# A change to a kernel

A Trainium2 kernel in raw Bass. Each change is traced through the code before it is run; then its result is given, and at the end why.

## The kernel

This version passes the check below. Parts that the changes do not touch are left out, as marked.

~~~python
from contextlib import ExitStack
import numpy as np
import concourse.bass as bass
from concourse import mybir
F32 = mybir.dt.float32
BF16 = mybir.dt.bfloat16
I32 = mybir.dt.int32
U32 = mybir.dt.uint32
ALU = mybir.AluOpType
ACT = mybir.ActivationFunctionType
AX = mybir.AxisListType
P = 128
NB = 16
D = 256
KC = D // P
NH = 16
LN_EPS = 1e-5
class Chain:
    def __init__(self, eng, sem, per, first=0):
        self.eng, self.sem, self.per, self.first = eng, sem, per, first
    def start(self, rnd):
        self.base, self.n = self.first + rnd * self.per, 0
    def link(self, ins):
        self.n += 1
        ins.then_inc(self.sem, 1)
        self.eng.wait_ge(self.sem, self.base + self.n)
    def end(self):
        assert self.n == self.per, (self.n, self.per)
class Loads:
# ... lines 30 to 39 left out
    def fetch(self, eng):
        for k, src in self.sources.items():
            eng.dma_start(self.tiles[k][:], src).then_inc(self.sem, 16)
# ... lines 43 to 58 left out
def rounds(eng, front, back):
    front(0)
    front(1)
    back(0)
    with eng.Fori(2, NB) as b:
# ... lines 64 to 78 stand in the diff
    with eng.Fori(1, n) as i:
        body(i)
def stage_semaphores(nc, ctx, prefix):
# ... lines 82 to 90 left out
def count(value):
    return max(value, 0) if isinstance(value, int) else value
def bcast(ap, n):
    return ap.unsqueeze(2).to_broadcast([ap.shape[0], ap.shape[1], n])
def layer_norm_stats(nc, link, r, stats, mv, ve, fence):
    link(nc.vector.bn_stats(stats[:, :], r))
    nc.vector.sem_inc(fence, 1)
    link(nc.vector.bn_aggr(mv[:, :], stats[:, :]))
    return nc.vector.tensor_scalar(ve[:, :], mv[:, 1:2], LN_EPS, None, ALU.add)
class ZeroRows:
# ... lines 101 to 104 left out
    def fetch(self, eng):
        for i in range(self.n):
            eng.dma_start(self.dram[i], self.rows).then_inc(self.sem, 16)
class Sorted:
# ... lines 109 to 122 left out
    def mark(self, nc, link, iota, idxf):
# ... lines 124 to 126 left out
        with nc.allow_low_precision(reason="the sums are 0 or 1"):
            link(nc.vector.tensor_reduce(self.mask[:, 4:4 + NB, :], self.oh.rearrange("p k b e -> p b e k"), AX.X, ALU.add))
# ... lines 129 to 137 left out
    def place(self, nc, link, ps_rank, ps_count):
        E, K, cum = self.E, self.K, self.cum
        link(nc.vector.tensor_scalar(self.tiles[:], ps_count, 1.0 / P, (P - 1) / P - (P - 1) / (2 * P), ALU.mult, ALU.add))
        link(nc.vector.tensor_scalar(cum[0][:, 8:8 + E], self.tiles[:], NEAREST, NEAREST, ALU.add, ALU.subtract))
# ... lines 142 to 144 left out
        link(nc.vector.tensor_tensor(self.base[:], self.upto, self.tiles[:], ALU.subtract))
# ... lines 146 to 149 left out
        link(nc.vector.tensor_reduce(self.slot.rearrange("p k b -> p (k b)"), self.slots.rearrange("p k b e -> p (k b) e"), AX.X, ALU.add))
        return nc.vector.tensor_copy(self.slot_u[:], self.slot[:])
    def experts(self, nc, link, number):
# ... lines 153 to 155 left out
        link(nc.vector.tensor_reduce(self.expf[:], self.past[:], AX.X, ALU.add))
# ... lines 157 to 161 left out
def mx_scales(nc, link, v, amax, scale, inv):
    link(nc.vector.tensor_reduce(amax, v, AX.X, ALU.max, apply_absolute_value=True))
# ... lines 164 to 166 left out
def mx_round(nc, link, v, m):
# ... lines 168 to 171 left out
    return nc.vector.tensor_tensor(v, v, m, ALU.subtract)
WG, WROWS, BL = 12, 4, 32
def attention_stage(nc, g, name, w, biases, causal, to_conv, ahead, mxw=None):
    HD = D // NH
    X, ident = g["X"], g["ident"]
    with ExitStack() as ctx:
        sb = lambda n, s, dt=F32: ctx.enter_context(nc.sbuf_tensor(f"{name}_{n}", s, dt))
        sem = stage_semaphores(nc, ctx, name)
# ... lines 180 to 186 stand in the diff
        kM = sb("kM", [P, KC, 2, P])
        vz = [sb(f"vz_{u}", [P, NH, 2 * HD]) for u in range(2)]
        if causal:
# ... lines 190 to 193 left out
        probT = sb("probT", [P, NH, P])
        rec, spread, one = sb("rec", [P, NH]), sb("spread", [P, NH, HD]), sb("one", [P, 1])
        recT = sb("recT", [P, KC, P])
# ... lines 197 to 203 stand in the diff
        ps_xv = ps("ps_xv", [P, 2, D])
        ps_pT = ps("ps_pT", [P, 4, P])
        pT_bank = (ps_pT, ps_qk.rearrange("p i c s -> p (i c) s"))
        ps_o = ps("ps_o", [P, 2, KC, P])
        ps_y = ps_o.rearrange("p a c s -> p a (c s)")
# ... lines 209 to 213 left out
        rec_ready, spread_ready, rT_done, rT_in, y_done, y_read = sem("rec_ready"), sem("spread_ready"), sem("rT_done"), sem("rT_in"), sem("y_done"), sem("y_read")
        ve_ready, rstd_ready, xn_ready, x_out = sem("ve_ready"), sem("rstd_ready"), sem("xn_ready"), sem("x_out")
        nT_done, nT_in, zeros_set = sem("nT_done"), sem("nT_in"), sem("zeros_set")
# ... lines 217 to 222 stand in the diff
            wv = [sb(f"wv{u}", [P, NBL, BL]) for u in range(2)]
            wm, wamax = sb("wm", [P, NBL, BL]), sb("wamax", [P, NBL])
            wscale, winv = ([sb(f"{n}{u}", [P, NBL]) for u in range(2)] for n in ("wscale", "winv"))
# ... lines 226 to 228 left out
        with nc.Block() as block:
            @block.sync
            def _(sp):
                def row(b):
                    sp.wait_ge(xT_done, b)
                    sp.dma_start(xs[:], X[:, b, :]).then_inc(xs_in, 16)
                def weights(i, u):
                    if not isinstance(i, int):
# ... lines 237 to 239 left out
                if mxw:
# ... lines 241 to 245 left out
                    with sp.Fori(1, WG // 2) as j:
# ... lines 247 to 256 left out
            def _(pe):
                pe.wait_ge(w.sem, w.total)
                pe.wait_ge(zeros_set, 1)
                def x_transposed(b):
                    pe.wait_ge(xs_in, 16 * b + 16)
                    pe.wait_ge(v_in, b)
                    for c in range(KC):
                        m = nc.tensor.transpose(ps_xv[:, 0, c * P:(c + 1) * P], xs[:, c * P:(c + 1) * P], ident[:])
# ... lines 265 to 294 left out
                def probs_transposed(b, i):
# ... lines 296 to 298 left out
                    for e in range(4):
                        m = nc.tensor.transpose(pT_bank[i % 2][:, e, :], prob[:, 4 * GROUPS[i] + e, :], ident[:])
                    m.then_inc(pT_done, 1)
                def values(b, u, c):
# ... lines 303 to 311 stand in the diff
                            h = 8 * c + 2 * t + e
                            m = nc.tensor.matmul(ps_o[32 * t:32 * t + 32, 0, c, :], vz[u][:, h, :], probT[:, h, :],
                                                 start=e == 0, stop=e == 1)
                    if c == KC - 1:
                        m.then_inc(pv_done, 1)
                def sums_transposed(b):
                    pe.wait_ge(spread_ready, b + 1)
                    for c in range(KC):
                        m = nc.tensor.transpose(ps_o[:, 1, c, :], spread[:, 8 * c:8 * c + 8, :].rearrange("p h d -> p (h d)"), ident[:])
# ... lines 321 to 334 stand in the diff
                        scores(k)
                    if has(1):
                        x_transposed(k + 1)
# ... lines 338 to 345 stand in the diff
                        values(k - 1, 1 - u, 0)
                    if has(1):
                        project(k + 1)
                    if has(-1):
                        values(k - 1, 1 - u, 1)
                        sums_transposed(k - 1)
                    if has(1):
                        project_values(k + 1)
                    if has(-1):
                        output(k - 1)
# ... lines 356 to 362 stand in the diff
                if biases:
                    act.wait_ge(zeros_set, 1)
# ... lines 365 to 368 left out
                def queries(b):
                    act.wait_ge(qk_done, b + 1)
                    act.wait_ge(s_done, b)
                    for c in range(KC):
                        if biases:
                            m = nc.scalar.activation(qT[:, c, :], ps_qk[:, 0, c, :], ACT.Identity, bias=bqs[:, c:c + 1],
# ... lines 375 to 393 left out
                def sums_in(b):
                    act.wait_ge(rT_done, b + 1)
                    act.wait_ge(o_ready, b)
                    nc.scalar.copy(recT[:], ps_o[:, 1]).then_inc(rT_in, 1)
                def result_in(b):
                    act.wait_ge(nT_done, b + 1)
                    nc.scalar.copy(g["QT"][:, :, :, b], ps_o[:, 1]).then_inc(nT_in, 1)
                def period(k, u, has):
                    if has(1):
                        x_in(k + 1)
# ... lines 404 to 411 stand in the diff
                    if has(0):
                        exps(k, u, 0)
                        exps(k, u, 1)
                    if has(1):
                        queries(k + 1)
                    if has(-1):
                        sums_in(k - 1)
                    if has(0):
                        exps(k, u, 2)
# ... lines 421 to 427 stand in the diff
                if causal:
# ... lines 429 to 439 stand in the diff
                    dve.wait_ge(s_done, b)
                    for c in range(KC):
                        for e in range(2):
                            if biases:
# ... lines 444 to 449 left out
                def values_in(b, u):
# ... lines 451 to 456 left out
                    if biases:
# ... lines 458 to 461 left out
                def row_max(b):
                    dve.wait_ge(s_done, b + 1)
                    for i in range(2):
                        nc.vector.tensor_reduce(nmax[:, 2 * i:2 * i + 2], ps_s[:, 2 * i:2 * i + 2], AX.X, ALU.max,
# ... lines 466 to 470 left out
                def divide(b):
                    dve.wait_ge(pv_done, b + 1)
# ... lines 473 to 492 stand in the diff
                    dve.wait_ge(x_out, b + 1)
                    cb.end()
                if mxw:
                    cw = Chain(dve, dmx, 6)
# ... lines 497 to 500 left out
                def weights_rounded(i, u):
                    dve.wait_ge(wscaled, i + 1)
                    mx_round(nc, cw.link, wv[u][:], wm[:]).then_inc(wrounded, 1)
# ... lines 504 to 510 stand in the diff
                        row_max(k)
                    if quantise:
# ... lines 513 to 516 left out
                        divide(k - 1)
                    if has(1):
                        values_in(k + 1, 1 - u)
# ... lines 520 to 529 stand in the diff
                    pool.wait_ge(rec_ready, b + 1)
                    pool.wait_ge(rT_done, b)
                    nc.gpsimd.tensor_tensor(spread[:], bcast(rec[:, :], HD), one[:, :].unsqueeze(2).to_broadcast([P, NH, HD]),
# ... lines 533 to 535 left out
                    nc.gpsimd.tensor_tensor(wv[u][:], wv[u][:], bcast(winv[u][:, :], BL), ALU.mult).then_inc(wscaled, 1)
                def weights_out(i, u):
                    pool.wait_ge(wrounded, i + 1)
# ... lines 539 to 545 stand in the diff
                        weights_scaled(k - 2, u)
                        weights_out(k - 2, u)
# ... lines 548 to 554 stand in the diff
    X, ident, QT = g["X"], g["ident"], g["QT"]
    with ExitStack() as ctx:
        sb = lambda n, s, dt=F32: ctx.enter_context(nc.sbuf_tensor(f"conv_{n}", s, dt))
# ... lines 558 to 564 left out
        os_, res, mv, ve, rstd = ([sb(f"{n}{u}", shape) for u in range(2)] for n, shape in (
            ("os", [P, KC, P]), ("res", [P, D]), ("mv", [P, 2]), ("ve", [P, 1]), ("rstd", [P, 1])))
# ... lines 567 to 570 left out
        kv_ready, y_done, y_read, out_ready = sem("kv_ready"), sem("y_done"), sem("y_read"), sem("out_ready")
# ... lines 572 to 574 left out
        with nc.Block() as block:
            @block.gpsimd
            def _(pool):
# ... lines 578 to 588 left out
                def row(b, u):
                    pool.wait_ge(ve_ready, b + 1)
                    pool.wait_ge(x_out, count(b - 1))
                    nc.gpsimd.tensor_tensor(rstd[u][:, 0:1], ve[u][:, 0:1], g["mhalf"][:, 0:1], ALU.pow).then_inc(rstd_ready, 1)
                rounds2(pool, row, nothing)
            @block.tensor
            def _(pe):
                def head_pair(k):
                    h = 2 * k
                    for u in range(2):
# ... lines 599 to 601 left out
                        pe.wait_ge(y_read, count(2 * (h + u) - 2))
# ... lines 603 to 609 left out
                pe.wait_ge(y_read, 2 * H)
                def row(b, u):
                    pe.wait_ge(os_in, b + 1)
                    pe.wait_ge(res_in, count(b - 1))
                    for c in range(KC):
                        m = nc.tensor.transpose(yT[u][:, c * P:(c + 1) * P], os_[u][:, c, :], ident[:])
# ... lines 616 to 632 left out
            def _(dve):
                dve.wait_ge(w.sem, w.total)
                cr = Chain(dve, chain, 2)
# ... lines 636 to 640 left out
                def head_pair(k, ahead=True):
                    for u in range(2):
                        h = 2 * k + u
                        dve.wait_ge(y_done, h + 1)
                        for c in range(KC):
                            q = QT[:, c, bass.ds(h * I, I), :].unsqueeze(2).to_broadcast([P, I, I, NB])
                            dve.wait_ge(out_ready, count(2 * h + c - 1))
                            nc.vector.tensor_tensor(prod[c][:], y[u][:, c], q, ALU.mult).then_inc(y_read, 1)
                        if ahead:
                            diagonal(h + 2, u)
                        for c in range(KC):
                            dve.wait_ge(y_read, 2 * h + c + 1)
                            nc.vector.tensor_reduce(outT[:, c, bass.ds(h * I, I), :], prod[c].rearrange("p i j b -> p j b i"),
                                                    AX.X, ALU.add).then_inc(out_ready, 1)
# ... lines 655 to 658 left out
                def front(b, u):
                    cr.start(b)
                    dve.wait_ge(oT_done, b + 1)
                    nc.vector.tensor_tensor(res[u][:], yT[u], X[:, b, :], ALU.add).then_inc(res_in, 1)
                    dve.wait_ge(res_in, b + 1)
                    dve.wait_ge(rstd_ready, count(b - 1))
                    layer_norm_stats(nc, cr.link, res[u][:], stats, mv[u], ve[u], fence).then_inc(ve_ready, 1)
                    cr.end()
                def back(b, u):
                    dve.wait_ge(rstd_ready, b + 1)
                    nc.vector.tensor_scalar(X[:, b, :], res[u][:], mv[u][:, 0:1], rstd[u][:, 0:1], ALU.subtract,
# ... lines 670 to 675 left out
def prepare_stage(nc, g, q, w13q, w2q, pos_dram, cos_t, sin_t, ahead):
    E = 8
    HF, N = RHD // 2, NB * 2
    with ExitStack() as ctx:
        sb = lambda n, s, dt=F32: ctx.enter_context(nc.sbuf_tensor(f"pr_{n}", s, dt))
# ... lines 681 to 686 left out
        with nc.Block() as block:
# ... lines 688 to 709 left out
            def _(dve):
                dve.wait_ge(loaded, 32)
                ch = Chain(dve, steps, 2 + 2 * 6 + 1)
# ... lines 713 to 715 left out
                for i, (quarter, shift) in enumerate(((0.0, 0.0), (0.25, np.pi / 2))):
                    ch.link(nc.vector.tensor_scalar(turns[:], ang[:], 1 / (2 * np.pi), quarter, ALU.mult, ALU.add))
                    ch.link(nc.vector.tensor_scalar(turns[:], turns[:], NEAREST, NEAREST, ALU.add, ALU.subtract))
# ... lines 719 to 728 left out
            def _(act):
                def pair(k):
                    for u in range(2):
                        i = 2 * k + u
                        act.wait_ge(t_done, i + 1)
                        if isinstance(k, int) and k >= E // 2:
# ... lines 735 to 747 left out
def mx_limits(nc, link, v, amax, least, most):
    link(nc.vector.tensor_reduce(amax, v, AX.X, ALU.max, apply_absolute_value=True))
# ... lines 750 to 759 left out
def sparse_mx_stage(nc, g, w, w13q, w2q, zeroed, xbuf, ybuf, ahead):
# ... lines 761 to 765 left out
    X, ident, ident_b = g["X"], g["ident"], g["ident_b"]
    with ExitStack() as ctx:
        sb = lambda n, s, dt=F32: ctx.enter_context(nc.sbuf_tensor(f"mx_{n}", s, dt))
        bank = [ctx.enter_context(nc.psum_tensor(f"mx_bank{i}", [P, 512], F32)) for i in (0, 1, 4, 5, 6, 7)]
# ... lines 770 to 791 left out
        stats, mv, ve, rstd = sb("stats", [P, 6]), sb("mv", [P, NB, 2]), sb("ve", [P, NB]), sb("rstd", [P, NB])
# ... lines 793 to 800 left out
        ps_y = [bank[2 + u].rearrange("p (t d) -> p t d", t=2) for u in range(2)]
# ... lines 802 to 813 left out
        sums, ve_ready, rstd_ready, x_out, dback, fence = (
            sem("sums"), sem("ve_ready"), sem("rstd_ready"), sem("x_out"), sem("dve_back"), sem("fence"))
        blocks = lambda a: a.rearrange("p t (n k) -> p (t n) k", k=MXBL)
        def groups(period, eng, lead, lag):
            def peeled(k):
                period(k // 2, k % 2, lambda i: 0 <= k + i < G)
            for k in range(-lead, 4):
                peeled(k)
            with eng.Fori(2, G // 2 - 1) as j:
                for u in range(2):
                    period(j, u, lambda i: True)
            for k in range(G - 2, G + lag):
                peeled(k)
        with nc.Block() as block:
            @block.sync
            def _(sp):
# ... lines 830 to 832 left out
                def period(j, u, has):
                    k = 2 * j + u
                    if has(0):
                        if not isinstance(k, int) or k >= 2:
# ... lines 837 to 842 left out
                groups(period, sp, 0, 2)
            @block.tensor
            def _(pe):
                pe.wait_ge(w.sem, w.total)
                def rows_transposed(i):
                    pe.wait_ge(qT_in, count(i - 1))
                    for r in range(QROWS):
                        for c in range(KC):
                            m = nc.tensor.transpose(ps_r[i % 2][:, r, c, :], X[:, QROWS * i + r, c * P:(c + 1) * P], ident[:])
# ... lines 852 to 863 left out
                def shared_transposed(r):
                    pe.wait_ge(sh_ready, r + 1)
                    for c in range(F // P):
                        m = nc.tensor.transpose(ps_t[:, c, :], sh[r % 2][:, c * P:(c + 1) * P], ident[:])
# ... lines 868 to 908 left out
                def group_down(k, e):
                    pe.wait_ge(qh_in, k + 1)
                    for t in range(T):
                        if t % 2 == 0:
                            pe.wait_ge(y_in, count(2 * (k - 1) + t // 2 + 1))
                        for c in range(F // P):
                            m = nc.tensor.matmul(ps_y[t // 2][:, t % 2, :], hqT[k % 2][:, t, c, :],
# ... lines 916 to 945 left out
            def _(act):
# ... lines 947 to 959 left out
                def weighted(i):
                    act.wait_ge(topn_ready, 1)
                    act.wait_ge(xq_ready, count(i - 1))
                    for r in range(QROWS):
                        b = QROWS * i + r
                        for k in range(K):
                            m = nc.scalar.activation(xv[i % 2][:, r, k, :], X[:, b, :], ACT.Copy, scale=topn[:, k, b:b + 1])
                    m.then_inc(xv_ready, 1)
                def period(j, u, has):
# ... lines 969 to 980 left out
                    if has(-1):
# ... lines 982 to 985 left out
                        for i in range(2):
# ... lines 987 to 989 left out
                            nc.scalar.copy(ysb[1 - u][:, 2 * i:2 * i + 2, :], ps_y[i]).then_inc(y_in, 1)
# ... lines 991 to 997 left out
                groups(period, act, 1, 1)
# ... lines 999 to 1004 left out
            def _(dve):
                ch = Chain(dve, steps, 11 + order.links())
# ... lines 1007 to 1022 left out
                ch.link(nc.vector.tensor_reduce(top.rearrange("p k b -> p (k b)"), order.slots.rearrange("p k b e -> p (k b) e"), AX.X, ALU.add))
# ... lines 1024 to 1031 left out
                cx = Chain(dve, dx, 8)
                def quantise(i):
# ... lines 1034 to 1040 left out
                    cx.link(nc.vector.tensor_tensor(v, v, m, ALU.subtract))
# ... lines 1042 to 1047 left out
                def accumulate(r):
                    dve.wait_ge(sy_done, r + 1)
                    nc.vector.tensor_tensor(acc[:, r, :], ps_sy, X[:, r, :], ALU.add).then_inc(acc_ready, 1)
                ch_ = Chain(dve, dh, 4)
                cc = Chain(dve, dc, 1)
                def period(j, u, has):
# ... lines 1054 to 1073 left out
                cb = Chain(dve, dback, 2 * NB)
                def combine(b):
# ... lines 1076 to 1080 left out
                    layer_norm_stats(nc, cb.link, acc[:, b, :], stats, mv[:, b, :], ve[:, b:b + 1], fence).then_inc(ve_ready, 1)
                def normalise(b):
                    dve.wait_ge(rstd_ready, b + 1)
                    nc.vector.tensor_scalar(X[:, b, :], acc[:, b, :], mv[:, b, 0:1], rstd[:, b:b + 1], ALU.subtract,
                                            ALU.mult).then_inc(x_out, 1)
                for i in range(NPAIR):
                    shared_hidden(i)
                    quantise(i)
# ... lines 1089 to 1092 left out
                groups(period, dve, 0, 1)
                cb.start(0)
# ... lines 1095 to 1109 left out
                cb.end()
                dve.wait_ge(x_out, NB)
            @block.gpsimd
            def _(pool):
# ... lines 1114 to 1121 left out
                def period(j, u, has):
                    k = 2 * j + u
                    if has(0):
# ... lines 1125 to 1127 left out
                        nc.gpsimd.tensor_tensor(hv[u][:], hv[u][:], hm[u][:], ALU.subtract).then_inc(hr_ready, 1)
                groups(period, pool, 0, 0)
# ... lines 1130 to 1139 left out
                for b in range(NB):
                    pool.wait_ge(ve_ready, b + 1)
                    nc.gpsimd.tensor_tensor(rstd[:, b:b + 1], ve[:, b:b + 1], g["mhalf"][:, 0:1], ALU.pow).then_inc(rstd_ready, 1)
# ... lines 1143 to 1146 left out
def rounds2(eng, front, back):
# ... lines 1148 to 1150 left out
    with eng.Fori(1, NB // 2) as k:
# ... lines 1152 to 1156 left out
def woven(eng, slot, n=8):
# ... lines 1158 to 1161 left out
    with eng.Fori(0, NB // 2 - 1) as k:
# ... lines 1163 to 1165 left out
def cross_stage(nc, g, w, ctx_rows, cos_t, sin_t, ahead):
    H, KH, HD, HF = 16, 4, RHD, RHD // 2
    REP, NG, NT, NP_ = H // KH, KH, 2, H // 2
    EPS, SCALE = 1e-6, float(np.float32(1.0) / np.sqrt(np.float32(HD)))
    X, ident = g["X"], g["ident"]
    with ExitStack() as ctx:
        sb = lambda n, s, dt=F32: ctx.enter_context(nc.sbuf_tensor(f"x_{n}", s, dt))
        ps = lambda n, s, dt=F32: ctx.enter_context(nc.psum_tensor(f"x_{n}", s, dt))
# ... lines 1174 to 1190 left out
        res = sb("res", [P, D])
        stats, mv, ve, rstd = sb("stats", [P, 6]), sb("mv", [P, 2]), sb("ve", [P, 1]), sb("rstd", [P, 1])
# ... lines 1193 to 1195 left out
        ps_y = ps_p.rearrange("p t e s -> p (t e s)")[:, 0:D]
        ps_o = ps("o", [P, REP, P])
        QBANK = (2, 3, 0, 1)
        sem = stage_semaphores(nc, ctx, "x")
        S = {n: sem(n) for n in (
            "xs_in", "cT_in", "xT_done", "xT_in", "k_done", "v_done", "v_in", "q_done", "ksq_ready", "qsq_ready",
            "k_parts", "k_mean", "q_parts", "k_ready", "kT_done", "kT_in", "q_ready", "qT_done", "qT_in", "q_mean", "rq_ready", "rs_ready",
            "tabs_ready", "s_done", "nb_ready", "exp_ready", "p_ready", "pT_done", "pT_in", "pv_done", "oT_in", "y_done", "y_read",
            "ve_ready", "rstd_ready", "x_out", "fence", "max_ready", "dve_back", "pool_front", "ns_ready", "rsum_ready")}
        with nc.Block() as block:
            @block.sync
            def _(sp):
                def row(b):
                    sp.wait_ge(S["xT_done"], b)
                    sp.dma_start(xs[:], X[:, b, :]).then_inc(S["xs_in"], 16)
                    sp.wait_ge(S["v_done"], 2 * b)
                    sp.dma_start(cT[:], ctx_rows[b] if isinstance(b, int) else
# ... lines 1213 to 1217 left out
            def _(pe):
# ... lines 1219 to 1224 left out
                def keys_transposed(b, i):
                    pe.wait_ge(S["k_ready"], NT * b + i + 1)
                    for h in range(KH):
                        m = nc.tensor.transpose(F[i][:, h, :], kr[i][:, h, :], ident[:])
# ... lines 1229 to 1231 left out
                def queries_transposed(b, j):
                    pe.wait_ge(S["q_ready"], NG * b + j + 1)
                    for h in range(REP):
                        m = nc.tensor.transpose(F[QBANK[j]][:, h, :], qr[:, j, h, :], ident[:])
                    m.then_inc(S["qT_done"], 1)
                def front(b, u, i):
                    if i == 0:
                        pe.wait_ge(S["xs_in"], 16 * b + 16)
                        pe.wait_ge(S["qT_in"], NG * b)
                        for c in range(KC):
                            m = nc.tensor.transpose(F[0][:, c, :], xs[:, c * P:(c + 1) * P], ident[:])
# ... lines 1243 to 1270 left out
                def probs_transposed(b, i):
                    pe.wait_ge(S["p_ready"], NP_ * b + i + 1)
                    pe.wait_ge(S["pT_in"], NP_ * b + i)
                    if i == 0:
                        pe.wait_ge(S["y_read"], b)
                    for e in range(2):
                        for kt in range(NT):
                            m = nc.tensor.transpose(ps_p[:, kt, e, :], prob[i % 2][:, e, kt * P:(kt + 1) * P], ident[:])
                    m.then_inc(S["pT_done"], 1)
                def values(b, u, j):
                    pe.wait_ge(S["pT_in"], NP_ * b + 2 * j + 2)
                    pe.wait_ge(S["oT_in"], NG * b + j)
                    for kt in range(NT):
                        m = nc.tensor.matmul(ps_o.rearrange("p r d -> p (r d)"), v[u][:, kt, j * HD:(j + 1) * HD],
                                             pT[j % 2][:, kt].rearrange("p r s -> p (r s)"), start=kt == 0, stop=kt == NT - 1)
                    m.then_inc(S["pv_done"], 1)
                def output(b):
                    for h in range(H):
                        if h % REP == 0:
                            pe.wait_ge(S["oT_in"], NG * b + h // REP + 1)
                        m = nc.tensor.matmul(ps_y, oT[:, h, :], wo[:, h, :], start=h == 0, stop=h == H - 1)
# ... lines 1292 to 1312 left out
            def _(act):
# ... lines 1314 to 1356 left out
                def values_in(b, j):
# ... lines 1358 to 1360 left out
                    nc.scalar.copy(oT[:, REP * j:REP * (j + 1), :], ps_o[:]).then_inc(S["oT_in"], 1)
# ... lines 1362 to 1381 left out
            def _(dve):
# ... lines 1383 to 1385 left out
                cb = Chain(dve, S["dve_back"], 2)
                def own_part(bank, which, own_, ss, sq):
                    nc.vector.tensor_reduce(ss, sq, AX.X, ALU.add)
# ... lines 1389 to 1433 left out
                def row_max(b, u, i):
# ... lines 1435 to 1438 left out
                    nc.vector.tensor_reduce(mx[:, hs], ps_s[i % 2][:], AX.X, ALU.max).then_inc(S["max_ready"], 1)
# ... lines 1440 to 1449 left out
                def take_output(b):
                    dve.wait_ge(S["y_done"], b + 1)
                    nc.vector.tensor_tensor(res[:], ps_y, X[:, b, :], ALU.add).then_inc(S["y_read"], 1)
                def result(b):
                    cb.start(b)
                    dve.wait_ge(S["y_read"], b + 1)
                    layer_norm_stats(nc, cb.link, res[:], stats, mv, ve, S["fence"]).then_inc(S["ve_ready"], 1)
                    cb.end()
                    dve.wait_ge(S["rstd_ready"], b + 1)
                    nc.vector.tensor_scalar(X[:, b, :], res[:], mv[:, 0:1], rstd[:, 0:1], ALU.subtract,
                                            ALU.mult).then_inc(S["x_out"], 1)
                    dve.wait_ge(S["x_out"], b + 1)
                def slot(b, u, i, has):
# ... lines 1463 to 1468 left out
                    if i == 0 and has(-1):
                        result(b - 1)
# ... lines 1471 to 1483 left out
                result(NB - 1)
            @block.gpsimd
            def _(pool):
                cp = Chain(pool, S["pool_front"], NT)
# ... lines 1488 to 1516 left out
                def deviation(b):
                    pool.wait_ge(S["ve_ready"], b + 1)
                    nc.gpsimd.tensor_tensor(rstd[:, 0:1], ve[:, 0:1], g["mhalf"][:, 0:1], ALU.pow).then_inc(S["rstd_ready"], 1)
# ... lines 1520 to 1533 left out
def sparse_moe_stage(nc, g, w_sh, w_ex, zeroed, xbuf, ybuf, out):
# ... lines 1535 to 1539 left out
    X, ident = g["X"], g["ident"]
    with ExitStack() as ctx:
        sb = lambda n, s, dt=F32: ctx.enter_context(nc.sbuf_tensor(f"m_{n}", s, dt))
        bank = [ctx.enter_context(nc.psum_tensor(f"m_bank{i}", [P, 512], F32)) for i in range(8)]
# ... lines 1544 to 1556 left out
        stats, mv, ve, rstd = sb("stats", [P, 2, 6]), sb("mv", [P, NB, 2]), sb("ve", [P, NB]), sb("rstd", [P, NB])
# ... lines 1558 to 1564 left out
        ps_y = [bank[6 + u][:, 0:D] for u in range(2)]
# ... lines 1566 to 1573 left out
        hT_done, hT_in, y_done, y_read = sem("hT_done"), sem("hT_in"), sem("y_done"), sem("y_read")
        got_in = [sem(f"got_in{i}") for i in range(DEPTH)]
        sums = [sem(f"sums{u}") for u in range(2)]
        ve_ready, rstd_ready, x_out, dback, fence, stored = (
            sem("ve_ready"), sem("rstd_ready"), sem("x_out"), sem("dve_back"), sem("fence"), sem("stored"))
        def tile_periods(eng, period, lead, lag):
            def peeled(k):
                period(k // 2, k % 2, lambda i: 0 <= k + i < TILES)
            lo, hi = 4, (TILES - 4) // 2
            for k in range(-lead, lo):
                peeled(k)
            with eng.Fori(lo // 2, hi) as j:
                for u in range(2):
                    period(j, u, lambda i: True)
            for k in range(2 * hi, TILES + lag):
                peeled(k)
        with nc.Block() as block:
            @block.sync
            def _(sp):
                w_ex.fetch(sp)
                sp.wait_ge(scattered, 16 * RK * NB)
                def load(j, u, has):
                    k = 2 * j + u
                    if has(0):
                        if not isinstance(k, int) or k >= 2:
                            sp.wait_ge(xT_done, k - 1)
                        sp.dma_start(xs[u][:], xbuf[bass.ds(k * P, P), :]).then_inc(xs_in[u], 16)
                    if has(-4):
                        sp.wait_ge(y_read, k - 3)
                        sp.dma_start(ybuf[bass.ds((k - 4) * P, P), :], ysb[u][:]).then_inc(y_stored[u], 16)
                tile_periods(sp, load, 0, 4)
                for b in range(NB):
                    sp.wait_ge(x_out, b + 1)
                    sp.dma_start(out[b], X[:, b, :]).then_inc(stored, 16)
                sp.wait_ge(stored, 16 * NB)
            @block.tensor
            def _(pe):
                pe.wait_ge(w_sh.sem, w_sh.total)
                def rows_transposed(i):
                    pe.wait_ge(qT_in, count(i - 1))
                    for r in range(QROWS):
                        for c in range(KC):
                            m = nc.tensor.transpose(ps_q[i % 2][:, r, c, :], X[:, QROWS * i + r, c * P:(c + 1) * P], ident[:])
# ... lines 1617 to 1631 left out
                def shared_transposed(r, u):
                    pe.wait_ge(hs_ready, SE * r + (3 if u == 0 else SE))
                    pe.wait_ge(sT_in, count(2 * (r - 1) + u + 1))
                    for i in range(4 * u, min(4 * u + 4, NCH)):
                        n = LASTK if i == NCH - 1 else P
                        m = nc.tensor.transpose(ps_t[u][0:n, i % 4, :], hs[r % 2][:, i * P:i * P + n], ident[:])
                    m.then_inc(sT_done, 1)
                def shared_down(r, u):
# ... lines 1640 to 1642 left out
                    for i in range(4 * u, min(4 * u + 4, NCH)):
                        n = LASTK if i == NCH - 1 else P
                        m = nc.tensor.matmul(ps_y[0], hTs[0:n, i, :], wsd[0:n, i, :], start=i == 0, stop=i == NCH - 1)
# ... lines 1646 to 1658 left out
                def tokens_transposed(k):
# ... lines 1660 to 1662 left out
                    for c in range(KC):
                        m = nc.tensor.transpose(ps_x[u][:, c, :], xs[u][:, c * P:(c + 1) * P], ident[:])
                    m.then_inc(xT_done, 1)
                def hidden_transposed(k):
# ... lines 1667 to 1669 left out
                    for i in range(2):
                        m = nc.tensor.transpose(ps_t[u][0:FH, i, :], h[u][:, i * FH:(i + 1) * FH], ident[:])
# ... lines 1672 to 1680 left out
                def tile_down(k, e):
                    u = k % 2
                    pe.wait_ge(hT_in, k + 1)
                    pe.wait_ge(y_read, count(k - 1))
                    for i in range(2):
                        m = nc.tensor.matmul(ps_y[u], hT[u][:, i, :], wed[:, bass.ds(e, 1), i, :].rearrange("p a d -> p (a d)"),
# ... lines 1687 to 1717 left out
                pe.wait_ge(y_read, TILES)
# ... lines 1719 to 1769 left out
            def _(dve):
                ch = Chain(dve, steps, 11 + order.links())
# ... lines 1772 to 1774 left out
                ch.link(nc.vector.tensor_reduce(mx[:], ps_l[:, :, 0:RE], AX.X, ALU.max))
                nc.vector.tensor_tensor(lg[:], ps_l[:, :, 0:RE], bcast(mx[:, :], RE), ALU.subtract).then_inc(lg_ready, 1)
                dve.wait_ge(exp_ready, 1)
                ch.link(nc.vector.tensor_reduce(tops[:], pr[:], AX.X, ALU.add))
# ... lines 1779 to 1807 left out
                def tile_period(j, u, has):
# ... lines 1809 to 1814 left out
                    if has(-1):
# ... lines 1816 to 1818 left out
                        nc.vector.tensor_copy(ysb[1 - u][:], ps_y[1 - u]).then_inc(y_read, 1)
                cb = Chain(dve, dback, 2 * NB)
                cb.start(0)
                def combine(i):
# ... lines 1823 to 1833 left out
                    for u in range(2):
                        b = 2 * i + u
                        dve.wait_ge(sums[u], RK * (i + 1))
                        layer_norm_stats(nc, cb.link, acc[:, b, :], stats[:, u, :], mv[:, b, :], ve[:, b:b + 1], fence).then_inc(ve_ready, 1)
# ... lines 1838 to 1863 left out
            def _(pool):
                pool.wait_ge(slots_ready, 1)
                pool.wait_ge(zeroed.sem, zeroed.total)
                for k in range(RK):
                    for b in range(NB):
                        nc.gpsimd.indirect_dma_start(xbuf, bass.IndirectOffsetOnAxis(ap=slot_u[:, k, b:b + 1], axis=0),
                                                     X[:, b, :], None).then_inc(scattered, 16)
# ... lines 1871 to 1876 left out
                def deviation(b):
                    pool.wait_ge(ve_ready, b + 1)
                    nc.gpsimd.tensor_tensor(rstd[:, b:b + 1], ve[:, b:b + 1], g["mhalf"][:, 0:1], ALU.pow).then_inc(rstd_ready, 1)
# ... lines 1880 to 1888 left out
def build(nc, t, out):
    with ExitStack() as ctx:
        g = {}
        sb = lambda n, s, dt=F32: ctx.enter_context(nc.sbuf_tensor(n, s, dt))
# ... lines 1893 to 1898 left out
        started, stored = ctx.enter_context(nc.semaphore("started")), ctx.enter_context(nc.semaphore("stored"))
# ... lines 1900 to 1904 left out
        with ExitStack() as part:
# ... lines 1906 to 1914 left out
            g["QT"] = part.enter_context(nc.sbuf_tensor("QT", [P, KC, P, NB], F32))
            with nc.Block() as block:
                @block.sync
                def _(sp):
                    sp.dma_start(g["X"][:], t["x"].rearrange("b s d -> s b d")).then_inc(started, 16)
# ... lines 1920 to 1926 left out
                def _(dve):
# ... lines 1928 to 1931 left out
                    nc.vector.tensor_copy(g["ident_b"][:], g["ident"][:]).then_inc(stored, 1)
# ... lines 1933 to 1939 left out
        first = ctx.enter_context(ExitStack())
# ... lines 1941 to 2021 left out
~~~

## The check

Each version is built for the chip and then run in the instruction-level simulator with its race detector on. The run must end, and the outputs must be finite and agree with the reference within bounds. A version can fail by a data race, a semaphore race, a deadlock, NaN or inf, wrong values, a read of memory that it has not written, or a refusal by the build. The simulator fills memory that was never written with NaN and refuses most reads of bytes that still belong to an earlier tile.

## Change 1, to the kernel above

~~~diff
--- before.py
+++ after.py
@@ -64,15 +64,15 @@
         front(b)
         back(b - 1)
     back(NB - 1)
-def periods(eng, period):
+def periods(eng, period, first=1, last=2):
     def peeled(k):
         period(k, k % 2, lambda i: 0 <= k + i < NB)
-    peeled(0)
-    peeled(1)
-    with eng.Fori(1, NB // 2 - 1) as j:
+    for k in range(2 * first):
+        peeled(k)
+    with eng.Fori(first, NB // 2 - 1) as j:
         for u in range(2):
             period(2 * j + u, u, lambda i: True)
-    for k in range(NB - 2, NB + 2):
+    for k in range(NB - 2, NB + last):
         peeled(k)
 def each(eng, body, n=NB):
     body(0)
@@ -180,7 +180,7 @@
         ps = lambda n, s: ctx.enter_context(nc.psum_tensor(f"{name}_{n}", s, F32))
         if biases:
             bqk, bv, bo = w["bqk"], w["bv"], w["bo"]
-            bqs = sb("bqs", [P, KC])
+            bqs, ones_row = sb("bqs", [P, KC]), sb("ones_row", [1, P])
         xs = sb("xs", [P, D])
         xT = sb("xT", [P, KC, P])
         qT = sb("qT", [P, KC, P])
@@ -197,7 +197,7 @@
         oT = sb("oT", [P, KC, P])
         res = sb("res", [P, D])
         if to_conv:
-            xn = sb("xn", [P, D])
+            xn = [sb(f"xn{u}", [P, D]) for u in range(2)]
         stats, mv, ve, rstd = sb("stats", [P, 6]), sb("mv", [P, 2]), sb("ve", [P, 1]), sb("rstd", [P, 1])
         ps_s = ps("ps_s", [P, 4, 4, P])
         ps_qk = ps("ps_qk", [P, 2, KC, P])
@@ -217,6 +217,7 @@
         dback, fence = sem("dve_back"), sem("fence")
         PG = NH // 4
         GROUPS = (0, 2, 1, 3)
+        span = (2, 3) if to_conv else (1, 2)
         if mxw:
             mx_dram, mxq = mxw
             NBL = WROWS * D // BL
@@ -303,9 +304,8 @@
                     if c == 0:
                         pe.wait_ge(v_in, b + 1)
                         if to_conv:
-                            pe.wait_ge(nT_in, b)
-                        else:
-                            pe.wait_ge(y_read, b)
+                            pe.wait_ge(nT_in, count(b - 1))
+                        pe.wait_ge(y_read, b)
                     pe.wait_ge(pT_in, b * PG + 3 + c)
                     for e in range(2):
                         for t in range(4):
@@ -321,14 +321,18 @@
                     m.then_inc(rT_done, 1)
                 def output(b):
                     pe.wait_ge(o_ready, b + 1)
+                    if biases:
+                        nc.tensor.matmul(ps_y[:, 0, :], ones_row[0:1, :], bo[0:1, :], start=True, stop=False)
                     for c in range(KC):
                         m = nc.tensor.matmul(ps_y[:, 0, :], oT[:, c, :], w["wo"][:, c, :],
-                                             start=c == 0, stop=c == KC - 1)
+                                             start=c == 0 and not biases, stop=c == KC - 1)
                     m.then_inc(y_done, 1)
-                def result_transposed(b):
+                def result_transposed(b, u):
                     pe.wait_ge(xn_ready, b + 1)
+                    pe.wait_ge(nT_in, b)
+                    pe.wait_ge(y_read, min(b + 2, NB) if isinstance(b, int) else b + 2)
                     for c in range(KC):
-                        m = nc.tensor.transpose(ps_o[:, 1, c, :], xn[:, c * P:(c + 1) * P], ident[:])
+                        m = nc.tensor.transpose(ps_o[:, 1, c, :], xn[u][:, c * P:(c + 1) * P], ident[:])
                     m.then_inc(nT_done, 1)
                 def period(k, u, has):
                     if has(0):
@@ -338,8 +342,8 @@
                     if has(-1):
                         probs_transposed(k - 1, 0)
                         probs_transposed(k - 1, 1)
-                    if has(-2) and to_conv:
-                        result_transposed(k - 2)
+                    if has(-3) and to_conv:
+                        result_transposed(k - 3, 1 - u)
                     if has(-1):
                         probs_transposed(k - 1, 2)
                         probs_transposed(k - 1, 3)
@@ -356,7 +360,7 @@
                 x_transposed(0)
                 project(0)
                 project_values(0)
-                periods(pe, period)
+                periods(pe, period, *span)
             @block.scalar
             def _(act):
                 act.wait_ge(w.sem, w.total)
@@ -404,8 +408,8 @@
                     if has(-1):
                         probs_in(k - 1, 0)
                         probs_in(k - 1, 1)
-                    if has(-2) and to_conv:
-                        result_in(k - 2)
+                    if has(-3) and to_conv:
+                        result_in(k - 3)
                     if has(-1):
                         probs_in(k - 1, 2)
                         probs_in(k - 1, 3)
@@ -421,7 +425,7 @@
                         exps(k, u, 3)
                 x_in(0)
                 queries(0)
-                periods(act, period)
+                periods(act, period, *span)
             @block.vector
             def _(dve):
                 dve.wait_ge(w.sem, w.total)
@@ -429,11 +433,12 @@
                     nc.vector.tensor_copy(mask[:], g["causal"][:, :].unsqueeze(1).to_broadcast([P, 4, P]))
                 if biases:
                     nc.vector.tensor_scalar(bqs[:], bqk[:, 0, :], float(HD) ** -0.5, None, ALU.mult)
+                    nc.vector.memset(ones_row[:], 1.0)
                 nc.vector.memset(one[:], 1.0)
                 nc.vector.memset(vz[0][:], 0.0)
                 nc.vector.memset(vz[1][:], 0.0).then_inc(zeros_set, 1)
                 dve.wait_ge(zeros_set, 1)
-                cb = Chain(dve, dback, 3 if biases else 2)
+                cb = Chain(dve, dback, 2)
                 def keys(b):
                     dve.wait_ge(qk_done, b + 1)
                     dve.wait_ge(q_in, b + 1)
@@ -473,20 +478,16 @@
                     dve.wait_ge(rT_in, b + 1)
                     dve.wait_ge(y_done, b)
                     nc.vector.tensor_tensor(oT[:], ps_o[:, 0], recT[:], ALU.mult).then_inc(o_ready, 1)
-                def result(b):
+                def result(b, u):
                     cb.start(b)
                     dve.wait_ge(y_done, b + 1)
-                    m = nc.vector.tensor_tensor(res[:], ps_y[:, 0, :], X[:, b, :], ALU.add)
-                    if biases:
-                        cb.link(m)
-                        m = nc.vector.tensor_tensor(res[:], res[:], bo[:], ALU.add)
-                    m.then_inc(y_read, 1)
+                    nc.vector.tensor_tensor(res[:], ps_y[:, 0, :], X[:, b, :], ALU.add).then_inc(y_read, 1)
                     dve.wait_ge(y_read, b + 1)
                     layer_norm_stats(nc, cb.link, res[:], stats, mv, ve, fence).then_inc(ve_ready, 1)
                     dve.wait_ge(rstd_ready, b + 1)
                     if to_conv:
-                        dve.wait_ge(nT_done, b)
-                        nc.vector.tensor_scalar(xn[:], res[:], mv[:, 0:1], rstd[:, 0:1], ALU.subtract,
+                        dve.wait_ge(nT_done, count(b - 1))
+                        nc.vector.tensor_scalar(xn[u][:], res[:], mv[:, 0:1], rstd[:, 0:1], ALU.subtract,
                                                 ALU.mult).then_inc(xn_ready, 1)
                     nc.vector.tensor_scalar(X[:, b, :], res[:], mv[:, 0:1], rstd[:, 0:1], ALU.subtract,
                                             ALU.mult).then_inc(x_out, 1)
@@ -504,7 +505,7 @@
                     dve.wait_ge(wrounded, i + 1)
                     cw.end()
                 def period(k, u, has):
-                    quantise = mxw and not isinstance(k, int)
+                    quantise = mxw and (not isinstance(k, int) or 2 <= k < NB - 2)
                     if has(-1):
                         reciprocals(k - 1, 1 - u)
                     if has(0):
@@ -520,10 +521,10 @@
                     if quantise:
                         weights_rounded(k - 2, u)
                     if has(-1):
-                        result(k - 1)
+                        result(k - 1, 1 - u)
                 keys(0)
                 values_in(0, 0)
-                periods(dve, period)
+                periods(dve, period, *span)
             @block.gpsimd
             def _(pool):
                 def spread_reciprocals(b):
@@ -539,7 +540,7 @@
                     nc.gpsimd.tensor_tensor(mxq[:, bass.ds(i, 1), :].rearrange("p a (n k) -> p (a n) k", k=BL), wv[u][:],
                                             bcast(wscale[u][:, :], BL), ALU.mult).then_inc(wq_ready, 1)
                 def period(k, u, has):
-                    quantise = mxw and not isinstance(k, int)
+                    quantise = mxw and (not isinstance(k, int) or 2 <= k < NB - 2)
                     if has(-1):
                         spread_reciprocals(k - 1)
                     if quantise:
@@ -548,7 +549,7 @@
                     if has(-1):
                         pool.wait_ge(ve_ready, k)
                         nc.gpsimd.tensor_tensor(rstd[:, 0:1], ve[:, 0:1], g["mhalf"][:, 0:1], ALU.pow).then_inc(rstd_ready, 1)
-                periods(pool, period)
+                periods(pool, period, *span)
 def conv_stage(nc, g, w):
     H, I = 16, 8
     N = I * I * NB
~~~

### Trace

1. The hunks in order.
- `periods` gains `first=1, last=2`. It peels `range(2 * first)`, loops `Fori(first, NB // 2 - 1)`, then peels up to `NB + last - 1`.
- `ones_row` [1, P] F32 in SBUF is added when `biases`.
- `xn` becomes two buffers [P, D].
- `span = (2, 3)` for `to_conv`, else `(1, 2)`.
- `values` waits `nT_in >= count(b - 1)` when `to_conv`, and always `y_read >= b`.
- `output` gets a K=1 matmul of `ones_row` and `bo[0:1]` into `ps_y[:, 0]`. The c == 0 matmul keeps `start` only without biases.
- `result_transposed(b, u)` waits also on `nT_in` and `y_read`, and reads `xn[u]`. PE and ACT call it and `result_in` with `k - 3`.
- DVE adds a memset of `ones_row`. `cb` has 2 links, the bias add is gone, and `result` writes `xn[u]` after `nT_done >= count(b - 1)`.
- `quantise` on DVE and Pool admits integer k in 2..13. All four engines pass `*span`.

2. Trips for `span = (2, 3)`. Peeled k = 0, 1, 2, 3; `Fori(2, 7)` gives k = 4..13; the tail is `range(14, 19)`, k = 14..18. In the loop `has` is always true. At k = 4, k - 3 = 1, and at k = 13, k + 1 = 14, both in range. `has(-3)` is first true at k = 3 (row 0) and last at k = 18 (row 15), so 16 rows in all. At k = 18 `has(-1)` and `has(0)` are false on every engine. For `(1, 2)` the old ranges return: peeled 0, 1, loop 2..13, tail 14..17.

3. Does quantisation still cover `WG` = 12 groups? Before, only the loop's k = 2..13 ran it, giving i = 0..11. Now k = 2, 3 are integers passing `2 <= k < NB - 2`, and 4..13 are dynamic: i = 0..11 again, parity u = k % 2 unchanged. DVE and Pool use the same condition. In the short span, integers are 0, 1, 14.., none admitted. The front lines of `weights_scaled`, and the lines at 497 to 500, are left out. Whether one of their waits misbehaves with integer i = 0 cannot be seen. The printed waits, `wscaled, i + 1` and `wrounded, i + 1`, give 1 at i = 0, and `bass.ds(0, 1)` is an ordinary slice.

4. `xn` slots. DVE calls `result(k - 1, 1 - u)`: row b = k - 1 has parity 1 - u, so slot b % 2. PE calls `result_transposed(k - 3, 1 - u)`: k - 3 has the same parity, slot b % 2. Is the overwrite guarded? Row b overwrites row b - 2's slot. `nT_done` reaches b - 1 when transposes 0..b - 2 are complete, and the wait is `count(b - 1)`: 0 at b = 0, 0 at b = 1, 1 at b = 2, 14 at b = 15. That is exactly enough. PE matmuls complete in program order, so the increment on the last transpose covers both. The read side waits `xn_ready >= b + 1`. Closed.

5. The bank of `ps_o`: 2 × 2 × 128 × 4 = 2048 bytes, one bank, shared by `ps_o[:, 0]`, `ps_o[:, 1]` and `ps_y`. The Trainium skill's PSUM page makes any two engines on one bank and quadrant a collision, so every accessor counts. In period k, PE runs `result_transposed(k - 3)`. Might DVE still read `ps_y[:, 0]` for row k - 2? The new wait `y_read >= b + 2` is k - 1, which `result(k - 2)`'s read supplies. Might ACT still read `ps_o[:, 1]` in `sums_in(k - 2)`? `divide(k - 2)` waited `rT_in >= k - 1`, `output(k - 2)` waited its `o_ready`, and `y_read` follows that output. Might ACT read the previous result in `result_in(k - 4)`? `pe.wait_ge(nT_in, b)` with b = k - 3 covers rows 0..k - 4. Closed for all three.

6. The following write in that bank is `values(k - 1, ., 0)`. ACT's `result_in(k - 3)` must be done: `count(b - 1)` with b = k - 1 is k - 2, exactly rows 0..k - 3. For b = 0 and 1 it is 0, and no transpose has been issued by k = 2. `y_read >= b` = k - 1 covers DVE. `sums_transposed(k - 1)` comes later in the same PE stream. ACT's `sums_in` ends before `divide`, through `rT_in`, and output waits on `o_ready`. No pair is left unordered.

7. Tail values. k = 16: `result_transposed(13)` needs `y_read >= 15`, given by row 14 in period 15. k = 17: b = 14 needs 16, the final count, from `result(15)` in DVE period 16. k = 18: b = 15 would need 17, but `min(17, 16)` gives 16. In the loop b = 1..10 is dynamic, b + 2 at most 12, so it needs no cap. Had the cap been missing, row 15 would wait for ever; it is present.

8. Deadlock test, period k. DVE `result(k - 1)` waits `nT_done >= k - 2`, i.e. `result_transposed(k - 3)`, which PE issues in period k ahead of `output(k - 1)`. That transpose needs `xn_ready >= k - 2` and `y_read >= k - 1`, both from DVE's periods up to k - 1, and `nT_in >= k - 3` from ACT's period k - 1. ACT's `result_in(k - 3)` sits between `probs_in(k - 1, 1)` and `probs_in(k - 1, 2)`, matching PE's order. `values(k - 1)` waits `nT_in >= k - 2`, which ACT supplies at that place, before needing anything from values. All edges point backwards. At k = 3, row 0 needs `xn_ready` 1, `y_read` 2, `nT_in` 0: rows 0 and 1 are done in DVE periods 1 and 2. No cycle.

9. Bias matmul. `ones_row[0:1, :]` is [1, 128] stationary, `bo[0:1, :]` is [1, 256] moving, and the product [128, 256] fills `ps_y[:, 0, :]`, 1 KiB inside one bank. Both sit on partition 0. `bo` was added to `res` [P, D] as `bo[:]`, so row 0 holds all D values; that rows are equal follows from its use as one bias per feature. Its load is covered by `pe.wait_ge(w.sem, w.total)`. `bo`'s dtype is set in left-out lines.
   Who writes `ones_row`? DVE's memset, ahead of the memset of `vz[1]` that carries `zeros_set`; PE waits `zeros_set >= 1`. The skill gives VectorE a strict FIFO queue whose next op does not start until the pipe has emptied, so the last memset finishing covers the earlier one.

10. Accumulation bits. The bias matmul has `start=True` over all four quadrants, clearing the bank's bits, then the two wo matmuls have `start=False` and add to columns whose bits it set. Is another group open? `values` for c = 1 closed before it, with `divide` read through `o_ready`, and `ps_o[:, 1]` holds finished transposes. Without biases, `start` is c == 0 as before. The sum is bias + oT·wo, then + X: the same arithmetic.

11. `Chain` count. `layer_norm_stats` links `bn_stats` and `bn_aggr`, n = 2, equal to `per` = 2, so `cb.end()` holds for both kinds of stage. With bases of 2b, `dback` is 2b + 1 and 2b + 2. The removed link guarded only the res-to-res add, which is also gone. The first link's operand `res` is ordered by `y_read >= b + 1`, and the next row's overwrite of `res` by `x_out >= b + 1`.

12. Space: 512 bytes for `ones_row` plus 1024 for the second `xn` per partition. The growth is small and the total cannot be formed.

13. Weighing. No printed line yields a fault. The riskiest new access is the delayed transpose into `ps_o[:, 1]` beside DVE's read of `ps_y[:, 0]` in the same bank; `pe.wait_ge(y_read, min(b + 2, NB) ...)` closes it. What remains is the unseen waits in the weight quantiser at integer i, and the unprinted space total. The forecast is a pass.

Verdict before the run: it passes the check (chance of passing: 87 in 100).

### Result

The version passed the check. It also gave the right result on a Trainium2 chip.

## Why change 1 passed

A near version failed with a data race:

~~~text
PsumBankConflict: PSUM bank conflict (core 0): DVE READ(a0_ps_o) and the earlier PE WRITE(a0_ps_o) both use PSUM bank 7, partitions 0-31, and nothing orders them: the earlier instruction is PE instruction #160 and engine DVE is only synchronized with PE instructions through #158.
Prior Instruction I-438 :  PE Matmult out=[dt.float32@a0_ps_o_set+384:[[512, 128], [1, 128]]] in=[dt.float32@ident_set:[[128, 128], [1, 128]], dt.float32@a0_xn_set+128:[[256, 128], [1, 128]]] start_tensor_calc=True stop_tensor_calc=True is_transpose=True tile_size=(128, 128) tile_position=(0, 0)  update:S[a0_nT_done]++1
[cut]
~~~

From that version to this one (the hunks that bear on the fault; 13 others are left out):

~~~diff
--- before.py
+++ after.py
@@ -327,9 +328,10 @@
                                              start=c == 0 and not biases, stop=c == KC - 1)
                     m.then_inc(y_done, 1)
-                def result_transposed(b):
+                def result_transposed(b, u):
                     pe.wait_ge(xn_ready, b + 1)
-                    pe.wait_ge(rT_in, min(b + 2, NB) if isinstance(b, int) else b + 2)
+                    pe.wait_ge(nT_in, b)
+                    pe.wait_ge(y_read, min(b + 2, NB) if isinstance(b, int) else b + 2)
                     for c in range(KC):
-                        m = nc.tensor.transpose(ps_o[:, 1, c, :], xn[:, c * P:(c + 1) * P], ident[:])
+                        m = nc.tensor.transpose(ps_o[:, 1, c, :], xn[u][:, c * P:(c + 1) * P], ident[:])
                     m.then_inc(nT_done, 1)
                 def period(k, u, has):
@@ -341,4 +343,7 @@
                         probs_transposed(k - 1, 0)
                         probs_transposed(k - 1, 1)
+                    if has(-3) and to_conv:
+                        result_transposed(k - 3, 1 - u)
+                    if has(-1):
                         probs_transposed(k - 1, 2)
                         probs_transposed(k - 1, 3)
@@ -353,10 +358,8 @@
                     if has(-1):
                         output(k - 1)
-                    if has(-2) and to_conv:
-                        result_transposed(k - 2)
                 x_transposed(0)
                 project(0)
                 project_values(0)
-                periods(pe, period)
+                periods(pe, period, *span)
             @block.scalar
             def _(act):
~~~

The weakest place is the one bank of `ps_o`, where `ps_y[:, 0, :]` and `ps_o[:, 1]` lie together. PE transposes row k - 3 into the second half, and DVE may still be reading row k - 2's output from the first. `pe.wait_ge(y_read, min(b + 2, NB) if isinstance(b, int) else b + 2)` asks for k - 1 reads, so row k - 2's read has finished. The next output, row k - 1, is issued later on PE.

The near version called `result_transposed(k - 2)` right after `output(k - 1)` and waited only on `xn_ready` and `rT_in`. `rT_in` covers ACT's read of the sums, not DVE's read. The message names a transpose of `a0_xn` at offset 384, which is `ps_o[:, 1, 1, :]`, as PE #160. DVE is synchronized through #158, likely the last matmul of `output`, which carries `y_done`. The DVE read is likely `result`'s `tensor_tensor` on `ps_y[:, 0, :]`.

The rule is in the message and on the skill's PSUM page: two engines on one bank and quadrant need an order, whatever the columns. The kernel before the change was protected by placement: the transpose of row k - 2 preceded `output(k - 1)`, and `xn_ready` followed row k - 2's read.

The trace in hindsight. The forecast was right. Step 5 decided it: it tested three reads of the bank and closed DVE's read of `ps_y[:, 0]` with the `y_read` wait; steps 6 to 8 recount correctly.
Step 9 is false in "whose next op does not start until the pipe has emptied": the VectorE page says an op that is not held starts earlier, and that the DRAIN is not a data-visibility fence. What the code shows is three more memsets in the same FIFO queue, the last carrying `zeros_set`.
Steps 3, 9 and 12 rested on left-out lines: the quantiser's waits at integer i, the dtype and equal rows of `bo`, and the space total. The result settles these doubts for this version.

To carry over. When a transpose or matmul is moved in PE's order and shares a PSUM bank with another result, list each engine that reads any column of that bank and check that a wait covers that engine's last read, directly or through a chain of waits, not only the read of the same half.
